# A change to a kernel

A Trainium2 kernel in raw Bass. Each change is traced through the code before it is run; then its result is given, and at the end why.

## The inputs

From the reference program:

~~~python
kernel_name = 'mk_decoder_preln_d2_seqx_r8_105e98'
~~~

The reference program's inputs, by name, type and shape:

~~~text
x: float32 [16, 128, 256]
ctx_1024: float32 [16, 128, 128]
mask_BxS2_bf1: bool [16, 128]
L0_attn_Wqkv: float32 [768, 256]
L0_attn_Wout: float32 [256, 256]
L0_xattn_Wq: float32 [256, 2048]
L0_xattn_Wk: float32 [128, 2048]
L0_xattn_Wv: float32 [128, 2048]
L0_xattn_Wo: float32 [2048, 256]
L0_xattn_gq: float32 [128]
L0_xattn_gk: float32 [128]
L0_ffn_router_weight: float32 [8, 256]
L0_ffn_sh_gate: float32 [1024, 256]
L0_ffn_sh_up: float32 [1024, 256]
L0_ffn_sh_down: float32 [256, 1024]
L0_ffn_r_gate: float32 [128, 256]
L0_ffn_r_up: float32 [128, 256]
L0_ffn_r_down: float32 [256, 128]
L1_attn_Wq: float32 [256, 256]
L1_attn_bq: float32 [256]
L1_attn_Wk: float32 [256, 64]
L1_attn_bk: float32 [64]
L1_attn_Wv: float32 [256, 64]
L1_attn_bv: float32 [64]
L1_attn_Wo: float32 [256, 256]
L1_attn_bo: float32 [256]
L1_xattn_Wq: float32 [256, 2048]
L1_xattn_Wk: float32 [128, 1024]
L1_xattn_Wv: float32 [128, 1024]
L1_xattn_Wo: float32 [2048, 256]
L1_ffn_gate_w: float32 [1024, 256]
L1_ffn_up_w: float32 [1024, 256]
L1_ffn_down_w: float32 [256, 1024]
~~~

## The kernel

This version passes the check below. Parts that the changes do not touch are left out, as marked.

~~~python
import numpy as np
import concourse.bass as bass
from concourse import mybir
from contextlib import ExitStack
F32 = mybir.dt.float32
BF16 = mybir.dt.bfloat16
F32R = mybir.dt.float32r
I32 = mybir.dt.int32
HIGH_BITS = -(1 << 12)
ALU = mybir.AluOpType
ACT = mybir.ActivationFunctionType
AX = mybir.AxisListType
P = 128
BATCHES = 16
PARTS = ((0, 0), (0, 1), (1, 0))
EMBED = 256
EC = EMBED // P
LN_EPS = 1e-5
NEG = -1e30
def nonneg(count):
    return max(count, 0) if isinstance(count, int) else count
class Chain:
    def __init__(self, engine, sem, per):
        self.engine, self.sem, self.per = engine, sem, per
# ... lines 25 to 42 left out
class Core:
    def __init__(self, nc, ctx):
# ... lines 45 to 48 left out
        self.rstd = ctx.enter_context(nc.sbuf_tensor("rstd", [P, BATCHES], F32))
# ... lines 50 to 57 left out
        self.grouped_columns = ctx.enter_context(nc.sbuf_tensor("grouped_columns", [P, 3 * EC + 8], F32))
# ... lines 59 to 61 left out
        self.region = [ctx.enter_context(nc.sbuf_tensor("weights_even", [P, 10240], F32)), None]
        self.banks = [ctx.enter_context(nc.psum_tensor(f"bank{n}", [P, 512], F32)) for n in range(8)]
        self.semaphores = [[ctx.enter_context(nc.semaphore(f"layer_{parity}_{k}")) for k in range(SEMAPHORES)]
                           for parity in ("even", "odd")]
        self.x_loaded = [ctx.enter_context(nc.semaphore(f"x_loaded_{c}")) for c in range(4)]
        self.weights_loaded = [ctx.enter_context(nc.semaphore(f"weights_loaded_{n}")) for n in range(6)]
# ... lines 68 to 71 left out
class Layer:
    def __init__(self, core, n, name, ctx):
        self.parity, self.used = n % 2, 0
        self.core, self.nc, self.name, self.ctx = core, core.nc, name, ctx
        self.h = self.sbuf("h", [P, EMBED], F32)
        self.hT = self.sbuf("hT", [P, EC, P], F32)
# ... lines 78 to 81 left out
        self.hT_filled = self.sem("hT_filled")
        self.hT_ready = self.sem("hT_ready")
        self.y_filled = self.sem("y_filled")
        self.x_updated = self.sem("x_updated")
        self.tail_chain = self.sem("tail_chain")
    def sbuf(self, name, shape, dtype=F32):
        return self.ctx.enter_context(self.nc.sbuf_tensor(f"{self.name}_{name}", shape, dtype))
    def sem(self, name):
        self.used += 1
        return self.core.semaphores[self.parity][self.used - 1]
    def clear_last_layers_semaphores(self, sp):
        last = [s.num for s in self.core.semaphores[1 - self.parity]]
# ... lines 94 to 99 left out
    def dve_normalise(self, dve, b):
        dve.wait_ge(self.hT_filled, nonneg(b))
# ... lines 102 to 104 left out
    def pe_transpose_h(self, pe, b, bank):
# ... lines 106 to 109 left out
        last.then_inc(self.hT_filled, 1)
    def act_copy_hT(self, act, b, bank):
        act.wait_ge(self.hT_filled, b + 1)
        act.activation(self.hT[:, :, :], bank[:, 0:EMBED].rearrange("p (c t) -> p c t", c=EC),
                       ACT.Copy).then_inc(self.hT_ready, 1)
# ... lines 115 to 127 left out
class Statistics:
    def __init__(self, layer, name, batches):
        self.core, self.batches = layer.core, batches
# ... lines 131 to 134 left out
    def dve(self, dve, first, k=1):
        core, columns = self.core, slice(first, first + self.batches)
# ... lines 137 to 144 left out
        dve.tensor_scalar(core.mean[:, columns].unsqueeze(2), self.mean_var[:, :, 0:1], 1.0, None, ALU.mult)
        dve.tensor_scalar(core.variance[:, columns].unsqueeze(2), self.mean_var[:, :, 1:2], LN_EPS, None, ALU.add)\
           .then_inc(self.variance_ready, 1)
    def pool_rstd(self, pool, first, k=1):
        core, columns = self.core, slice(first, first + self.batches)
        pool.wait_ge(self.variance_ready, k)
        pool.tensor_tensor(core.rstd[:, columns], core.variance[:, columns], core.minus_half[:, 0:self.batches],
# ... lines 152 to 154 left out
def setup(nc, core, x_dram, ident_dram, weights, dram):
    with ExitStack() as ctx:
        layer = Layer(core, 1, "setup", ctx)
# ... lines 158 to 162 left out
        def _(sp):
            for c in range(CHUNKS):
                batches = slice(c * CHUNK, (c + 1) * CHUNK)
                sp.dma_start(core.x[:, :].rearrange("p (b e) -> p b e", b=BATCHES)[:, batches, :],
                             x_dram[batches].rearrange("b p e -> p b e")).then_inc(core.x_loaded[c], 16)
                if c == 0:
                    sp.dma_start(core.ident[:, :], ident_dram).then_inc(ident_loaded, 16)
                    load_weights(sp, core, 0, weights[0])
# ... lines 171 to 183 left out
        def _(act):
            act.wait_ge(ident_loaded, 16)
            act.activation(core.ident_bf[:, :], core.ident[:, :], ACT.Copy)
            act.activation(core.minus_ident_bf[:, :], core.ident[:, :], ACT.Copy, scale=-1.0)
# ... lines 188 to 191 left out
def load_weights(sp, core, n, dram, places=None, parts=2):
    columns = dram.shape[1]
    for k in range(parts):
        a, e = columns * k // parts, columns * (k + 1) // parts
        place = places[k] if places else core.region[n % 2][:, a:e]
        sp.dma_start(place[:, 0:e - a], dram[:, a:e], max_dma_last_dim=8192)\
          .then_inc(core.weights_loaded[n], 16)
    return parts
WEIGHT_PARTS = 2
# ... lines 201 to 203 left out
def batch_there(b):
    return not isinstance(b, int) or 0 <= b < BATCHES
def causal_attention(nc, core, dram, weights, next_weights, high_weights, low_weights):
    HEADS, D = 16, 16
    SLOTS = 4
    PER = HEADS // SLOTS
    SCALE = float(D) ** -0.5
# ... lines 211 to 214 left out
    with ExitStack() as ctx:
        layer = Layer(core, n, "causal", ctx)
        sem, sbuf = layer.sem, layer.sbuf
        region = core.region[n]
        at = 0
        def place(columns, pattern=None, **sizes):
            nonlocal at
            part = region[:, at:at + columns]
# ... lines 223 to 230 stand in the diff
        parity = constants[:, 2 * D + P:]
# ... lines 232 to 238 stand in the diff
        kT = [place(EC * P, "p (c t) -> p c t", c=EC) for s in range(2)]
        values = [sbuf(f"values{s}", [P, HEADS, TILE]) for s in range(2)]
        maxima = [sbuf(f"maxima{s}", [P, SLOTS, PER], BF16) for s in range(2)]
        probs = place(SLOTS * PER * P, "p (g x) -> p g x", g=SLOTS)
# ... lines 243 to 249 stand in the diff
        bank_h, bank_qk, bank_qkT = core.banks[5:8]
        constants_loaded, constants_ready = sem("constants_loaded"), sem("constants_ready")
        qk_filled, qk_read, qk_ready = sem("qk_filled"), sem("qk_read"), sem("qk_ready")
        qkT_filled, q_bf_ready, q_own_ready = sem("qkT_filled"), sem("q_bf_ready"), sem("q_own_ready")
        k_ready, k_bf_ready = sem("k_ready"), sem("k_bf_ready")
        v_filled, v_ready = sem("v_filled"), sem("v_ready")
        scores_filled, max_ready, maxima_masked = sem("scores_filled"), sem("max_ready"), sem("maxima_masked")
        mask_laid = sem("mask_laid")
# ... lines 258 to 264 stand in the diff
        def chunk_at_end_of(t):
# ... lines 266 to 271 stand in the diff
            for t in range(-2, 2):
                step(t, t % 2)
            for t in range(2, BATCHES - 3, 2):
                step(t, 0)
# ... lines 276 to 284 left out
        def _(pool):
# ... lines 286 to 293 left out
            def mask_maxima(b, s, pair):
                for j in range(2):
# ... lines 296 to 299 left out
                    with nc.allow_low_precision("the maximum only shifts a softmax's exponents"):
                        pool.tensor_tensor(masked_maxima[g][:, :, :],
                                           maxima[s][:, g, :].unsqueeze(2).to_broadcast([P, PER, P]),
                                           later.unsqueeze(1).to_broadcast([P, PER, P]), ALU.subtract)\
                            .then_inc(maxima_masked, 1)
            def take_low(b):
                pool.wait_ge(weights_high, b + 1)
                pool.tensor_tensor(slice_of(low_weights, b), slice_of(to_split, b),
                                   slice_of(high_weights, b).bitcast(F32), ALU.subtract).then_inc(weights_low, 1)
# ... lines 309 to 315 left out
                if batch_there(t - 2) and not left_to_next(t - 2):
                    layer.pool_rstd(pool, t - 2, STATISTICS_STEPS)
                if chunk_at_end_of(t) is not None:
                    chunk_statistics.pool_rstd(pool, CHUNK * chunk_at_end_of(t), chunk_at_end_of(t))
# ... lines 320 to 349 stand in the diff
                for j in range(2):
                    g = 2 * pair + j
                    act.wait_ge(scoresT_filled, SLOTS * b + g + 1)
                    act.activation(probs[:, g, :], bank_scoresT[j][:, :], ACT.Exp, scale=SCALE)\
# ... lines 354 to 360 left out
            def copy_values(b, s):
                act.wait_ge(constants_ready, 2)
                act.wait_ge(v_filled, b + 1)
                act.wait_ge(out_filled, nonneg(HEADS * (b - 1)))
                act.activation(values[s][:, :, 0:D], bank_h[:, 0:EMBED].rearrange("p (h d) -> p h d", h=HEADS),
# ... lines 366 to 368 left out
                act.wait_ge(out_turned, nonneg(b))
                act.activation(outT, bank_out.rearrange("p (m q) -> p m q", m=PER), ACT.Copy).then_inc(outT_ready, 1)
            def take_high(b):
                if b == 0:
# ... lines 373 to 386 stand in the diff
                    lay_mask(t + 1, 0)
                if batch_there(t):
                    exponentials(t, 0)
                if batch_there(t + 1):
# ... lines 391 to 403 left out
        def _(dve):
            heads_step = Chain(dve, heads_chain, 1)
            tail_step = Chain(dve, layer.tail_chain, STATISTICS_STEPS)
            def multiply_by_tables(b):
                dve.wait_ge(constants_loaded, 16)
                dve.wait_ge(qk_filled, b + 1)
                source = bank_qk.rearrange("p (h x i) -> p h x i", x=2, i=HALF)
                with_sin = qk_sin.rearrange("p (h x i) -> p h x i", x=2, i=HALF)
                dve.tensor_tensor(qk_cos.rearrange("p (h d) -> p h d", d=D), bank_qk.rearrange("p (h d) -> p h d", d=D),
# ... lines 413 to 430 left out
            def normalise_heads(b):
# ... lines 432 to 435 left out
                dve.wait_ge(headsT_filled, nonneg(b))
# ... lines 437 to 439 left out
            def update_x(b):
                dve.wait_ge(layer.y_filled, b + 1)
                dve.tensor_tensor(core.batch_x(b), core.batch_x(b), bank_qk[:, 0:EMBED], ALU.add)\
                   .then_inc(layer.x_updated, 1)
            def statistics(b):
# ... lines 445 to 454 stand in the diff
                    update_x(t - 2)
                if batch_there(t + 1):
                    row_maxima(t + 1, 1 - s, 0)
                if batch_there(t - 2) and not left_to_next(t - 2):
# ... lines 459 to 467 left out
                if chunk_at_end_of(t) is not None:
                    dve.wait_ge(core.x_loaded[chunk_at_end_of(t)], 16)
                    chunk_statistics.dve(dve, CHUNK * chunk_at_end_of(t), chunk_at_end_of(t))
# ... lines 471 to 477 stand in the diff
                if pair == 0:
                    if isinstance(b, int) and b == 0:
                        pe.wait_ge(constants_ready, 2)
                    pe.wait_ge(q_bf_ready, b + 1)
# ... lines 482 to 490 left out
                for c in range(EC):
                    for j in range(2):
                        rows = of_slot(2 * pair + j)
                        last = pe.matmul(bank_scores[j][:, 2 * c * P:2 * (c + 1) * P], qT_bf[s][rows, c, :],
                                         kT_bf[s][rows, c, :, :], start=False, stop=(c == EC - 1),
# ... lines 496 to 507 left out
            def scores_transposed(b, s, pair):
                if pair == 0:
                    pe.wait_ge(q_own_ready, b + 1)
                    pe.wait_ge(k_ready, b + 1)
                for c in range(EC):
                    for j in range(2):
                        rows = of_slot(2 * pair + j)
                        last = pe.matmul(bank_scoresT[j][:, 2 * c * P:2 * (c + 1) * P], kT[s][rows, c, :],
                                         q_own[s][rows, c, :, :], start=False, stop=(c == EC - 1),
# ... lines 517 to 525 left out
                        h = m // 2 * (HEADS // EC) + g * 2 + m % 2
                        pe.matmul(bank_out[g * TILE:(g + 1) * TILE, m * P:(m + 1) * P], values[s][:, h, :],
                                  probs[:, g, m * P:(m + 1) * P], start=True, stop=True).then_inc(out_filled, 1)
            def turn(bank, source, filled):
# ... lines 530 to 553 stand in the diff
                        pe.wait_ge(v_ready, t + 1)
                    pe.wait_ge(layer.h_ready, t + 3)
                    turn(bank_h, layer.h[:, :], layer.hT_filled)
                if batch_there(t - 2):
                    pe.wait_ge(heads_ready, t - 1)
                    turn(bank_h[:, EMBED:2 * EMBED], heads[:, :, :].rearrange("p h d -> p (h d)"), headsT_filled)
                if batch_there(t + 1):
                    pe.wait_ge(qk_ready, t + 2)
                    pe.wait_ge(q_own_ready, nonneg(t + 1))
# ... lines 563 to 578 stand in the diff
                    scores(t + 1, 1 - s, 0)
                if batch_there(t):
                    scores_transposed(t, s, 1)
                if batch_there(t + 2):
# ... lines 583 to 600 left out
class Scratch:
    def __init__(self, layer, name, columns):
        blocks = columns // BLOCK
        self.columns, self.blocks = columns, blocks
        self.largest, self.scale, self.inverse = (layer.sbuf(f"{name}_{x}", [P, blocks])
                                                  for x in ("largest", "scale", "inverse"))
        self.scaled = layer.sbuf(f"{name}_scaled", [P, columns])
        self.rounder = layer.sbuf(f"{name}_rounder", [P, columns])
def dve_block_scale(dve, core, scratch):
    return dve.scalar_tensor_tensor(scratch.scale[:, :], scratch.largest[:, :], 1.0 / FP8_MAX,
                                    core.least_scale[:, 0:1].to_broadcast([P, scratch.blocks]), ALU.mult, ALU.max)
def dve_scale(dve, core, source, scratch, step, done):
# ... lines 613 to 615 left out
    step(dve.reciprocal(scratch.inverse[:, :], scratch.scale[:, :]))
# ... lines 617 to 623 left out
def pool_round(pool, scratch, out, step, done):
    step(pool.tensor_tensor(scratch.scaled[:, :], scratch.scaled[:, :], scratch.rounder[:, :], ALU.add))
    step(pool.tensor_tensor(scratch.scaled[:, :], scratch.scaled[:, :], scratch.rounder[:, :], ALU.subtract))
    pool.tensor_tensor(out.rearrange("p (b k) -> p b k", k=BLOCK),
                       scratch.scaled[:, :].rearrange("p (b k) -> p b k", k=BLOCK),
                       scratch.scale[:, :].unsqueeze(2).to_broadcast([P, scratch.blocks, BLOCK]), ALU.mult)\
# ... lines 630 to 648 left out
def normed_cross_attention(nc, core, dram, next_weights, high_weights, low_weights):
    HEADS, D = 16, P
# ... lines 651 to 654 left out
    with ExitStack() as ctx:
        layer = Layer(core, n, "cross1", ctx)
        sem, sbuf = layer.sem, layer.sbuf
        region = core.region_of_values
        wvT = region[:, 0:HEADS * P].rearrange("p (h c) -> p h c", h=HEADS)
        wo = region[:, HEADS * P:HEADS * (P + EMBED)].rearrange("p (h n) -> p h n", h=HEADS)
        work = sbuf("work", [P, 10 * PER * P])
        areas = [work[:, k * PER * P:(k + 1) * PER * P] for k in range(10)]
        qT, kT, probs = ([four(a) for a in areas[2 * k:2 * k + 2]] for k in range(3))
        q_copy, k_scaled, q_squares, k_squares = (four(a) for a in areas[6:10])
        probsT = [sbuf(f"{half}_probsT", [P, PER, P], F32R) for half in ("high", "low")]
# ... lines 666 to 669 left out
        high = [sbuf(f"high{s}", [P, EC + 1, P], F32R) for s in range(2)]
        low = [sbuf(f"low{s}", [P, EC + 1, P], F32R) for s in range(2)]
# ... lines 672 to 705 left out
        def _(sp):
            layer.clear_last_layers_semaphores(sp)
            def load(b, s):
                sp.wait_ge(context_low, nonneg(b - 1))
                sp.wait_ge(layer.hT_filled, nonneg(b - 1))
# ... lines 711 to 719 left out
        def _(pool):
# ... lines 721 to 743 left out
            def low_context(b, s):
                pool.wait_ge(context_high, b + 1)
                pool.tensor_tensor(context_halves[s][1][:, :], context[s][:, :],
                                   context_halves[s][0][:, :].bitcast(F32), ALU.subtract).then_inc(context_low, 1)
# ... lines 748 to 764 left out
        def _(act):
# ... lines 766 to 768 left out
            def copy_high(b, s):
                act.wait_ge(layer.hT_filled, b + 1)
# ... lines 771 to 782 left out
            def exponentials(i, x):
# ... lines 784 to 786 left out
                for j in range(PER):
                    last = act.activation(probs[x][:, j, :], bank_scores[:, j * P:(j + 1) * P], ACT.Exp,
                                          scale=q_rms[x][:, j:j + 1], bias=shift[x][:, j:j + 1],
# ... lines 790 to 795 left out
            def square_k(i):
                act.wait_ge(k_filled, i + 1)
                act.wait_ge(k_summed, nonneg(i))
                act.activation(k_squares, four(bank_k), ACT.Square, scale=float(D) ** -0.5).then_inc(k_squared, 1)
# ... lines 800 to 803 left out
            def copy_kT(i, x):
                act.wait_ge(kT_filled, i + 1)
                act.wait_ge(scores_filled, nonneg(i - 1))
                act.activation(kT[x], four(bank_kT), ACT.Copy, scale=gain[:, 0:1]).then_inc(kT_ready, 1)
# ... lines 808 to 838 left out
        def _(dve):
            def fused_lows(k):
                dve.wait_ge(fused_high, k + 1)
                dve.tensor_tensor(fused_weights(k, 1), fused_banks[k][:, :], fused_weights(k, 0).bitcast(F32),
                                  ALU.subtract).then_inc(fused_low, 1)
# ... lines 844 to 865 left out
            def make_low_heads(i, x):
                dve.wait_ge(heads_high, i + 1)
                dve.tensor_tensor(heads[x][1][:, :, :], four(bank_out), heads[x][0][:, :, :].bitcast(F32),
                                  ALU.subtract).then_inc(heads_low, 1)
# ... lines 870 to 881 left out
            def make_low(b, s):
                dve.wait_ge(high_ready, b + 1)
                dve.tensor_tensor(low[s][:, :, :], bank_kT[:, 0:EMBED + P].rearrange("p (c t) -> p c t", t=P),
                                  high[s][:, :, :].bitcast(F32), ALU.subtract).then_inc(halves_ready, 1)
# ... lines 886 to 931 left out
        def _(pe):
            pe.wait_ge(core.weights_loaded[n], 16 * WEIGHT_PARTS)
# ... lines 934 to 952 left out
            def add_halves(out, s, chunks, first_column, g):
                jobs = [(c, a, b) for c in chunks for a, b in PARTS]
                for k, (c, a, b) in enumerate(jobs):
                    at = first_column + c % EC * HEADS * D + g * PER * D
                    half = (high, low)[a][s]
# ... lines 958 to 1050 left out
INTER = 1024
# ... lines 1052 to 1054 left out
def job_source(weights, k, i):
    w, c, half = gate_up_job(k)
    at = w * EC * INTER + (4 * half + i) * EMBED + c * P
    return weights[:, at:at + P]
def job_target(split, k):
    w, c, half = gate_up_job(k)
    at = w * EC * INTER + c * INTER + half * 512
    return split[:, at:at + 512]
def masked_cross_attention(nc, core, dram, next_weights, quantised_h, split):
    HEADS, D = 16, P
    KV_HEADS = HEADS // 2
    SHARE = HEADS // KV_HEADS
    BOTH = 2
# ... lines 1068 to 1070 left out
    SCALE = float(D) ** -0.5
# ... lines 1072 to 1074 left out
    with ExitStack() as ctx:
        layer = Layer(core, n, "cross4", ctx)
        sem, sbuf = layer.sem, layer.sbuf
# ... lines 1078 to 1087 left out
        wo = weight(HEADS * EMBED, "p (h n) -> p h n", h=HEADS)
# ... lines 1089 to 1093 left out
        hT = [[sbuf(f"{half}_hT{s}", [P, EC, BOTH, P], F32R) for half in ("high", "low")] for s in range(2)]
# ... lines 1095 to 1120 left out
        bank_q, bank_h, bank_scores = core.banks[0], core.banks[1], core.banks[2:4]
# ... lines 1122 to 1126 left out
        turned_filled, turned_high, turned_low = sem("turned_filled"), sem("turned_high"), sem("turned_low")
# ... lines 1128 to 1154 left out
        def _(sp):
            layer.clear_last_layers_semaphores(sp)
            def load(p, s):
                sp.wait_ge(layer.hT_filled, nonneg(BOTH * (p - 1)))
# ... lines 1159 to 1221 left out
        def _(act):
            def normalise_h(b):
                act.wait_ge(h_shift_ready, 2 if b >= LEFT_BY_ONE else 1)
                act.wait_ge(layer.hT_filled, nonneg(b))
                act.activation(layer.h[:, :], core.batch_x(b), ACT.Identity, bias=core.column(h_shift, b),
                               scale=core.column(core.rstd, b)).then_inc(layer.h_ready, 1)
            normalise_h(0)
            def copy_hT(b, p, s, k):
                act.wait_ge(layer.hT_filled, b + 1)
                act.wait_ge(q_filled, nonneg(GROUPS * (p - 1)))
                act.wait_ge(scores_filled, nonneg(GROUPS * (p - 1)))
                act.activation(contextT[s][:, k, :], bank_h[:, EMBED:EMBED + P], ACT.Copy)
                act.activation(hT[s][0][:, :, k, :], bank_h[:, 0:EMBED].rearrange("p (c t) -> p c t", c=EC),
                               ACT.Copy).then_inc(high_ready, 1)
# ... lines 1236 to 1247 left out
            def exponentials(i, x):
# ... lines 1249 to 1251 left out
                for j in range(JOBS):
                    last = act.activation(probs[x][:, j, :], bank_scores[x][:, j * P:(j + 1) * P], ACT.Exp,
                                          scale=SCALE, bias=shift[x][:, j:j + 1], accum_out=sums[x][:, j:j + 1])
# ... lines 1255 to 1272 left out
            def normalise(q):
                act.wait_ge(normed_shift_ready, q + 1)
                act.wait_ge(h_scaled, nonneg(q))
                for k in range(BOTH):
                    last = act.activation(normed[:, k * EMBED:(k + 1) * EMBED], core.batch_x(BOTH * q + k),
                                          ACT.Identity, bias=normed_shift[:, k:k + 1],
                                          scale=core.column(core.rstd, BOTH * q + k))
                last.then_inc(normed_ready, 1)
            def copy_late_weights(jobs):
                act.wait_ge(q_filled, GROUPS * PAIRS)
                for k in jobs:
                    act.wait_ge(turned_filled, k + 1)
                    act.activation(job_target(split[0], k), core.banks[k][:, :], ACT.Copy).then_inc(turned_high, 1)
# ... lines 1286 to 1311 left out
        def _(dve):
# ... lines 1313 to 1338 left out
            def inverse_h(q):
# ... lines 1340 to 1342 left out
                dve.reciprocal(scratch_h.inverse[:, :], scratch_h.scale[:, :]).then_inc(h_scale_chain, 1)
# ... lines 1344 to 1357 left out
            def make_low_hT(b, s, k):
                dve.wait_ge(high_ready, b + 1)
                dve.tensor_tensor(hT[s][1][:, :, k, :], bank_h[:, 0:EMBED].rearrange("p (c t) -> p c t", c=EC),
                                  hT[s][0][:, :, k, :].bitcast(F32), ALU.subtract).then_inc(low_ready, 1)
            for k in range(FUSED):
                dve.wait_ge(fused_high, k + 1)
                dve.tensor_tensor(fused_weights(k, 1), core.banks[FUSED_BANKS[k]][:, :],
                                  fused_weights(k, 0).bitcast(F32), ALU.subtract).then_inc(fused_low, 1)
                if k in TURNED_AFTER:
                    make_low_hT(TURNED_AFTER.index(k), 0, TURNED_AFTER.index(k))
            def make_low_heads(i, x):
                dve.wait_ge(heads_high, i + 1)
                dve.tensor_tensor(heads[x][1][:, :, :], four(bank_out), heads[x][0][:, :, :].bitcast(F32),
                                  ALU.subtract).then_inc(heads_low, 1)
# ... lines 1372 to 1383 left out
            def scale_slice(b, k):
                if isinstance(b, int) and b == 0:
                    dve.wait_ge(core.weights_loaded[n + 1], 16 * WEIGHT_PARTS)
# ... lines 1387 to 1397 left out
            def make_low_late_weights():
                for k in range(TURNED_EARLY):
                    dve.wait_ge(turned_high, k + 1)
                    dve.tensor_tensor(job_target(split[1], k), core.banks[k][:, :], job_target(split[0], k).bitcast(F32),
                                      ALU.subtract).then_inc(turned_low, 1)
# ... lines 1403 to 1445 left out
        def _(pe):
            pe.wait_ge(core.weights_loaded[n], 16 * WEIGHT_PARTS)
# ... lines 1448 to 1565 left out
def gated_mlp(nc, core, dram, next_weights):
    n = 2
    INTER, EXPERTS = 1024, 8
    TILES = INTER // P + 1
    QUAD = 4
# ... lines 1571 to 1576 left out
    with ExitStack() as ctx:
        layer = Layer(core, n, "mlp", ctx)
        sem, sbuf = layer.sem, layer.sbuf
# ... lines 1580 to 1585 left out
        hT = [sbuf(f"{name}_hT", [P, EC, QUAD * P], F32R) for name in ("high", "low")]
# ... lines 1587 to 1593 left out
        gap, ratio, both, share, weight_half = (sbuf(f"router{k}", [P, QUAD]) for k in range(5))
        bank_h, bank_y = core.banks[0:2], core.banks[6:8]
# ... lines 1596 to 1623 left out
        def _(pool):
            def low_inner(i):
                pool.wait_ge(inner_high, i + 1)
                pool.wait_ge(tile_down, downs(i - 2))
                pool.tensor_tensor(halves[i % 2][1][:, :], inner[i % 2][:, :],
                                   halves[i % 2][0][:, :].bitcast(F32), ALU.subtract).then_inc(inner_low, 1)
# ... lines 1630 to 1643 left out
        def _(act):
            act.wait_ge(core.weights_loaded[n], 16 * WEIGHT_PARTS)
# ... lines 1646 to 1650 left out
            def high_h(q):
                for c in range(EC):
                    act.wait_ge(layer.hT_filled, EC * q + c + 1)
                    act.wait_ge(tile_filled, TILES * q)
                    act.activation(hT[0][:, c, :], bank_h[c][:, :], ACT.Copy).then_inc(high_ready, 1)
            def tanh_of_gate(i):
                act.wait_ge(tile_filled, i + 1)
                act.wait_ge(gated_ready, nonneg(i - 1))
                act.activation(tanh[i % 2][:, :], bank_gate[i % 2][:, :], ACT.Tanh, scale=0.5).then_inc(tanh_ready, 1)
# ... lines 1660 to 1668 left out
            def copy_strips(q):
                act.wait_ge(strips_filled, q + 1)
                act.wait_ge(logits_filled, q)
                act.activation(strip_logits[:, :], bank_h[0][0:STRIP, :], ACT.Copy).then_inc(strips_copied, 1)
# ... lines 1673 to 1689 left out
        def _(dve):
            share_step = Chain(dve, share_chain, 3)
            tail_step = Chain(dve, layer.tail_chain, STATISTICS_STEPS)
            def low_weights(k):
                dve.wait_ge(weights_high, k + 1)
                dve.tensor_tensor(of_tile(split_weights[1], k), of_tile(region, k),
                                  of_tile(split_weights[0], k).bitcast(F32), ALU.subtract).then_inc(weights_low, 1)
            def normalise(q, j):
                b = QUAD * q + j
                dve.wait_ge(layer.hT_filled, EC * q)
                if b >= LEFT_BY_ONE:
                    dve.wait_ge(left.rstd_ready, 1)
                dve.tensor_scalar(h[:, j, :], core.batch_x(b), core.column(core.mean, b), core.column(core.rstd, b),
                                  ALU.subtract, ALU.mult).then_inc(layer.h_ready, 1)
# ... lines 1704 to 1796 left out
        def _(pe):
            def turn_h(q):
                pe.wait_ge(routed_added, QUAD * q)
                for c in range(EC):
# ... lines 1801 to 1804 left out
                    last.then_inc(layer.hT_filled, 1)
# ... lines 1806 to 1869 left out
def grouped_attention(nc, core, dram, next_weights):
    n = 3
    HEADS, D = 32, 8
# ... lines 1873 to 1876 left out
    SCALE = float(D) ** -0.5
    VW = 2 * D
    TILE = 2 * VW
    with ExitStack() as ctx:
        layer = Layer(core, n, "grouped", ctx)
        sem, sbuf = layer.sem, layer.sbuf
        region = core.region[n % 2]
        wq, wk, wo = (region[:, k * EC * EMBED:(k + 1) * EC * EMBED].rearrange("p (c n) -> p c n", c=EC)
                      for k in range(3))
        wv = region[:, 3 * EC * EMBED:3 * EC * EMBED + EC * GROUPS * D].rearrange("p (c n) -> p c n", c=EC)
        columns = core.grouped_columns
# ... lines 1888 to 1895 left out
        qT_bf = [sbuf(f"qT_bf{s}", [P, EC, P], BF16) for s in range(2)]
        q_own = [sbuf(f"q_own{s}", [P, EC, PER, P]) for s in range(2)]
        kT = [sbuf(f"kT{s}", [P, EC, P]) for s in range(2)]
        kT_bf = [sbuf(f"kT_bf{s}", [P, EC, PER, P], BF16) for s in range(2)]
# ... lines 1900 to 1906 left out
        headsT = sbuf("headsT", [P, EC, P])
# ... lines 1908 to 1911 left out
        v_filled, wide_ready = sem("v_filled"), sem("wide_ready")
        q_filled, q_ready, q_bf_ready, q_own_ready = sem("q_filled"), sem("q_ready"), sem("q_bf_ready"), sem("q_own_ready")
        k_ready, k_bf_ready = sem("k_ready"), sem("k_bf_ready")
# ... lines 1915 to 1920 left out
        headsT_filled, headsT_ready = sem("headsT_filled"), sem("headsT_ready")
# ... lines 1922 to 1939 left out
        def _(pool):
# ... lines 1941 to 1949 left out
            def narrow_q(b, s):
                pool.wait_ge(q_ready, b + 1)
                pool.wait_ge(scores_filled, nonneg(GROUPS * (b - 1)))
                pool.tensor_tensor(qT_bf[s][:, :, :], qT[:, :, :],
                                   core.ones[:, 0:1].unsqueeze(2).to_broadcast([P, EC, P]), ALU.mult)\
                    .then_inc(q_bf_ready, 1)
            def narrow_own_keys(b, s):
                pool.wait_ge(k_ready, b + 1)
# ... lines 1958 to 1980 left out
        def _(act):
# ... lines 1982 to 1986 left out
            def copy_queries(b):
                act.wait_ge(core.constants_loaded, CONSTANTS)
                act.wait_ge(q_filled, b + 1)
                act.wait_ge(q_bf_ready, nonneg(b))
# ... lines 1991 to 2001 left out
            def copy_values(b, s):
                act.wait_ge(constants_ready, 2)
                act.wait_ge(v_filled, b + 1)
                act.wait_ge(layer.y_filled, nonneg(b - 2))
# ... lines 2006 to 2009 left out
            def copy_keys(b, s):
# ... lines 2011 to 2017 left out
                last.then_inc(k_ready, 1)
# ... lines 2019 to 2023 left out
            def copy_hT(b):
                act.wait_ge(layer.hT_filled, b + 1)
                act.wait_ge(v_filled, nonneg(b))
                act.activation(layer.hT[:, :, :], bank_misc[:, 0:EMBED].rearrange("p (c t) -> p c t", c=EC),
                               ACT.Copy).then_inc(layer.hT_ready, 1)
            def copy_headsT(b):
                act.wait_ge(headsT_filled, b + 1)
                act.wait_ge(layer.y_filled, nonneg(b))
                act.activation(headsT[:, :, :], bank_misc[:, EMBED:2 * EMBED].rearrange("p (c t) -> p c t", c=EC),
                               ACT.Copy).then_inc(headsT_ready, 1)
            def normalise(b):
                act.wait_ge(layer.hT_filled, nonneg(b))
                act.activation(layer.h[:, :], core.batch_x(b), ACT.Identity, bias=core.column(h_shift, b),
                               scale=core.column(core.rstd, b)).then_inc(layer.h_ready, 1)
# ... lines 2038 to 2148 left out
        def _(pe):
# ... lines 2150 to 2236 left out
            def project_heads(b):
                pe.wait_ge(headsT_ready, b + 1)
                y = bank_misc[:, 0:EMBED]
                for c in range(EC):
                    last = pe.matmul(y, headsT[:, c, :], wo[:, c, :], start=(c == 0), stop=(c == EC - 1))
                last.then_inc(layer.y_filled, 1)
# ... lines 2243 to 2281 left out
def mx_mlp(nc, core, dram, out, quantised_h, split):
    n = 5
    TILES = INTER // P
    HALVES = INTER // 512
    WEIGHT_JOBS = 3 * EC * INTER // 512
# ... lines 2287 to 2290 left out
    with ExitStack() as ctx:
        layer = Layer(core, n, "mx", ctx)
        sem, sbuf = layer.sem, layer.sbuf
        raw = core.region[n % 2]
# ... lines 2295 to 2297 left out
        hT = [sbuf(f"{name}_hT", [P, EC, P], F32R) for name in ("high", "low")]
# ... lines 2299 to 2307 left out
        bank_h, bank_turn, bank_y = core.banks[0], core.banks[5:7], core.banks[7]
# ... lines 2309 to 2366 left out
        def _(act):
            def normalise(b):
                act.wait_ge(shift_ready, 1)
                act.wait_ge(h_scaled, b - QUANTISED_AHEAD)
                act.activation(normed[:, :], core.batch_x(b), ACT.Identity, bias=core.column(shift, b),
                               scale=core.column(core.rstd, b)).then_inc(normed_ready, 1)
# ... lines 2373 to 2501 left out
        def _(pe):
# ... lines 2503 to 2552 left out
            def last_batch(s):
                half = TILES // HALVES
# ... lines 2555 to 2629 left out
def packed_weights(v):
    wqkv = v["L0_attn_Wqkv"]
    wq, wk, wv = wqkv.reshape(3, EMBED, EMBED)
# ... lines 2633 to 2647 left out
def build(nc, core_inputs, out):
    with ExitStack() as ctx:
        core = Core(nc, ctx)
        weights = [core_inputs[f"weights_{n}"] for n in range(6) if f"weights_{n}" in core_inputs]
# ... lines 2652 to 2658 left out
        with nc.sbuf_tensor("weights_odd_late", [P, 6144], F32) as core.region[1]:
            gated_mlp(nc, core, core_inputs, weights[3])
            grouped_attention(nc, core, core_inputs, weights[4])
            with nc.sbuf_tensor("quantised_h", [P, BATCHES * EMBED], F32) as quantised_h, \
                    nc.sbuf_tensor("late_high", [P, 2 * EC * INTER], F32R) as late_high, \
                    nc.sbuf_tensor("late_low", [P, 2 * EC * INTER], F32R) as late_low:
                split = [late_high, late_low]
# ... lines 2666 to 2691 left out
~~~

## The check

Each version is built for the chip and then run in the instruction-level simulator with its race detector on. The run must end, and the outputs must be finite and agree with the reference within bounds. A version can fail by a data race, a semaphore race, a deadlock, NaN or inf, wrong values, a read of memory that it has not written, or a refusal by the build. The simulator fills memory that was never written with NaN and refuses most reads of bytes that still belong to an earlier tile. The race detector takes semaphore waits and drains, with what follows from them, as order. Queue order serves between TensorE's matmuls and transposes, except in the row-tile case below; on another engine it does not order a compute instruction's write after an earlier compute instruction's read, whatever the distance. It also counts as data races, when nothing orders them, two engines on one PSUM bank and 32-partition quadrant, reads included; two matmuls from different row tiles of one tiling mode into one bank and quadrant; and two Pool instructions in which different Q7 cores both read or both write the same 16 partitions, the cores being counted from each operand's start partition. A wait on an engine's compute instruction covers its earlier compute instructions. Most reads of SBUF or PSUM bytes last written under another tensor's name are refused, padding included.

## Change 1, to the kernel above

~~~diff
--- before.py
+++ after.py
@@ -223,8 +223,12 @@
             at += columns
             assert at <= region.shape[1]
             return part.rearrange(pattern, **sizes) if pattern else part
-        wqk = place(EC * 2 * EMBED, "p (c n) -> p c n", c=EC)
-        wv, wo = (place(EC * EMBED, "p (c n) -> p c n", c=EC) for k in range(2))
+        WEIGHT_JOBS = EC * 4 * EMBED // 512
+        raw = place(EC * 4 * EMBED)
+        split = [sbuf(f"{name}_weights", [P, EC * 4 * EMBED], F32R) for name in ("high", "low")]
+        wqk = [w[:, 0:EC * 2 * EMBED].rearrange("p (c n) -> p c n", c=EC) for w in split]
+        wv, wo = ([w[:, k * EC * EMBED:(k + 1) * EC * EMBED].rearrange("p (c n) -> p c n", c=EC) for w in split]
+                  for k in (2, 3))
         constants = sbuf("constants", [P, dram["causal_constants"].shape[1]])
         cosine, sine = constants[:, 0:D], constants[:, D:2 * D]
         later = constants[:, 2 * D:2 * D + P]
@@ -232,7 +236,10 @@
         mask_qk = sbuf("mask_qk", [P, P], BF16)
         masked_maxima = [sbuf(f"masked_maxima{j}", [P, PER, P], BF16) for j in range(SLOTS)]
         qk_cos, qk_sin, qk = (place(2 * EMBED) for k in range(3))
-        hT = [layer.hT, place(EC * P, "p (c t) -> p c t", c=EC)]
+        turned = [[sbuf(f"{name}_turned{s}", [P, 2 * EMBED], F32R) for name in ("high", "low")] for s in range(2)]
+        hT = [[half[:, 0:EMBED].rearrange("p (c t) -> p c t", c=EC) for half in turned[s]] for s in range(2)]
+        headsT = [[half[:, EMBED:2 * EMBED].rearrange("p (c t) -> p c t", c=EC) for half in turned[s]]
+                  for s in range(2)]
         qT_bf = [sbuf(f"qT_bf{s}", [P, EC, P], BF16) for s in range(2)]
         kT_bf = [sbuf(f"kT_bf{s}", [P, EC, 2, P], BF16) for s in range(2)]
         q_own = [place(EC * 2 * P, "p (c h t) -> p c h t", c=EC, h=2) for s in range(2)]
@@ -243,7 +250,6 @@
         outT = place(PER * P, "p (m q) -> p m q", m=PER)
         reciprocal = sbuf("reciprocal", [P, HEADS])
         heads = sbuf("heads", [P, HEADS, D])
-        headsT = sbuf("headsT", [P, EC, P])
         SLICE = SPLIT_COLUMNS // BATCHES
         to_split = core.region[n + 1]
         bank_scores, bank_scoresT, bank_out = core.banks[0:2], core.banks[2:4], core.banks[4]
@@ -258,7 +264,9 @@
         scoresT_filled, probs_ready = sem("scoresT_filled"), sem("probs_ready")
         out_filled, outT_ready, out_turned = sem("out_filled"), sem("outT_ready"), sem("out_turned")
         heads_chain, heads_ready = sem("heads_chain"), sem("heads_ready")
-        headsT_filled, headsT_ready = sem("headsT_filled"), sem("headsT_ready")
+        headsT_filled = sem("headsT_filled")
+        own_high, own_low = sem("own_high"), sem("own_low")
+        turned_high, turned_low = sem("turned_high"), sem("turned_low")
         weights_high, weights_low = sem("weights_high"), sem("weights_low")
         chunk_statistics = Statistics(layer, "chunk", CHUNK)
         block = ctx.enter_context(nc.Block())
@@ -266,6 +274,10 @@
             return t + 2 if t + 2 in range(1, CHUNKS) else None
         def begins(b):
             return isinstance(b, int) and b < 2
+        def turned_in(t):
+            return slice(0 if batch_there(t + 2) else EMBED, 2 * EMBED if batch_there(t - 2) else EMBED)
+        def turned_by(t):
+            return t + 3
         def slice_of(tensor, b):
             return tensor[:, bass.ds(b * SLICE, SLICE)]
         def batches(engine, step):
@@ -320,30 +332,33 @@
             batches(pool, step)
         @block.scalar
         def _(act):
-            def copy_hT(b, s):
-                act.wait_ge(layer.hT_filled, b + 1)
-                act.wait_ge(v_filled, nonneg(b - 1))
-                act.activation(hT[s][:, :, :], bank_h[:, 0:EMBED].rearrange("p (c t) -> p c t", c=EC),
-                               ACT.Copy).then_inc(layer.hT_ready, 1)
-            def copy_headsT(b):
-                act.wait_ge(headsT_filled, b + 1)
-                act.wait_ge(layer.y_filled, nonneg(b))
-                act.activation(headsT[:, :, :], bank_h[:, EMBED:2 * EMBED].rearrange("p (c t) -> p c t", c=EC),
-                               ACT.Copy).then_inc(headsT_ready, 1)
-            turned = bank_qkT.rearrange("p (x c t) -> p x c t", x=2, c=EC)
+            act.wait_ge(core.weights_loaded[n], 16 * WEIGHT_PARTS)
+            for k in range(WEIGHT_JOBS):
+                columns = slice(512 * k, 512 * (k + 1))
+                act.activation(split[0][:, columns], raw[:, columns], ACT.Copy).then_inc(own_high, 1)
+            def copy_turned(t, s):
+                if batch_there(t + 2):
+                    act.wait_ge(layer.hT_filled, t + 3)
+                if batch_there(t - 2):
+                    act.wait_ge(headsT_filled, t - 1)
+                act.wait_ge(v_filled, min(nonneg(t + 1), BATCHES))
+                act.wait_ge(layer.y_filled, nonneg(t - 3))
+                act.activation(turned[s][0][:, turned_in(t)], bank_h[:, turned_in(t)], ACT.Copy)\
+                   .then_inc(turned_high, 1)
+            qkT = bank_qkT.rearrange("p (x c t) -> p x c t", x=2, c=EC)
             def narrow_queries_and_own_keys(b, s):
                 act.wait_ge(constants_loaded, 16)
                 act.wait_ge(qkT_filled, b + 1)
                 act.wait_ge(scores_filled, nonneg(SLOTS * (b - 1)))
                 for h in range(2):
-                    last = act.activation(kT_bf[s][:, :, h, :], turned[:, 1], ACT.Copy, scale=parity[:, h:h + 1])
+                    last = act.activation(kT_bf[s][:, :, h, :], qkT[:, 1], ACT.Copy, scale=parity[:, h:h + 1])
                 last.then_inc(k_bf_ready, 1)
-                act.activation(qT_bf[s][:, :, :], turned[:, 0], ACT.Copy).then_inc(q_bf_ready, 1)
+                act.activation(qT_bf[s][:, :, :], qkT[:, 0], ACT.Copy).then_inc(q_bf_ready, 1)
             def copy_keys_and_own_queries(b, s):
                 act.wait_ge(scoresT_filled, nonneg(SLOTS * (b - 1)))
-                act.activation(kT[s][:, :, :], turned[:, 1], ACT.Copy).then_inc(k_ready, 1)
+                act.activation(kT[s][:, :, :], qkT[:, 1], ACT.Copy).then_inc(k_ready, 1)
                 for h in range(2):
-                    last = act.activation(q_own[s][:, :, h, :], turned[:, 0], ACT.Copy, scale=parity[:, h:h + 1])
+                    last = act.activation(q_own[s][:, :, h, :], qkT[:, 0], ACT.Copy, scale=parity[:, h:h + 1])
                 last.then_inc(q_own_ready, 1)
             def exponentials(b, pair):
                 act.wait_ge(out_filled, nonneg(HEADS * b))
@@ -373,14 +388,8 @@
                     act.wait_ge(core.weights_loaded[n + 1], 16 * WEIGHT_PARTS)
                 act.activation(slice_of(high_weights, b), slice_of(to_split, b), ACT.Copy).then_inc(weights_high, 1)
             def step(t, s):
-                if batch_there(t + 2):
-                    if batch_there(t - 2):
-                        act.wait_ge(headsT_filled, t - 1)
-                    copy_hT(t + 2, s)
-                if batch_there(t - 2):
-                    if batch_there(t + 2):
-                        act.wait_ge(layer.hT_filled, t + 3)
-                    copy_headsT(t - 2)
+                if batch_there(t + 2) or batch_there(t - 2):
+                    copy_turned(t, s)
                 if batch_there(t + 1):
                     narrow_queries_and_own_keys(t + 1, 1 - s)
                 if batch_there(t + 1) and not begins(t + 1):
@@ -445,10 +454,21 @@
                 dve.wait_ge(layer.x_updated, b + 1)
                 tail_step.start(b)
                 layer.dve_statistics(dve, b, tail_step)
+            def low_turned(t, s):
+                dve.wait_ge(turned_high, turned_by(t))
+                dve.tensor_tensor(turned[s][1][:, turned_in(t)], bank_h[:, turned_in(t)],
+                                  turned[s][0][:, turned_in(t)].bitcast(F32), ALU.subtract).then_inc(turned_low, 1)
             layer.dve_normalise(dve, 0)
+            for k in range(WEIGHT_JOBS):
+                columns = slice(512 * k, 512 * (k + 1))
+                dve.wait_ge(own_high, k + 1)
+                dve.tensor_tensor(split[1][:, columns], raw[:, columns], split[0][:, columns].bitcast(F32),
+                                  ALU.subtract).then_inc(own_low, 1)
             def step(t, s):
                 if batch_there(t + 1):
                     add_turned(t + 1)
+                if batch_there(t + 2) or batch_there(t - 2):
+                    low_turned(t, s)
                 if batch_there(t):
                     row_maxima(t, s, 1)
                 if batch_there(t - 2):
@@ -471,7 +491,6 @@
             batches(dve, step)
         @block.tensor
         def _(pe):
-            pe.wait_ge(core.weights_loaded[n], 16 * WEIGHT_PARTS)
             def of_slot(g):
                 return slice(ROWS * g, ROWS * (g + 1))
             def scores(b, s, pair):
@@ -530,24 +549,25 @@
                 for c in range(source.shape[1] // P):
                     last = pe.transpose(bank[:, c * P:(c + 1) * P], source[:, c * P:(c + 1) * P], core.ident[:, :])
                 last.then_inc(filled, 1)
+            def three_products(out, inputs, weights):
+                for c in range(EC):
+                    for x, y in PARTS:
+                        last = pe.matmul(out, inputs[x][:, c, :], weights[y][:, c, :],
+                                         start=(c == 0 and (x, y) == PARTS[0]),
+                                         stop=(c == EC - 1 and (x, y) == PARTS[-1]))
+                return last
             def project_values(b, s):
-                pe.wait_ge(layer.hT_ready, b + 1)
-                for c in range(EC):
-                    last = pe.matmul(bank_h[:, 0:EMBED], hT[s][:, c, :], wv[:, c, :],
-                                     start=(c == 0), stop=(c == EC - 1))
-                last.then_inc(v_filled, 1)
-            def project_heads(b):
-                pe.wait_ge(headsT_ready, b + 1)
-                for c in range(EC):
-                    last = pe.matmul(bank_qk[:, 0:EMBED], headsT[:, c, :], wo[:, c, :],
-                                     start=(c == 0), stop=(c == EC - 1))
-                last.then_inc(layer.y_filled, 1)
+                if b == 0:
+                    pe.wait_ge(own_low, WEIGHT_JOBS)
+                three_products(bank_h[:, 0:EMBED], hT[s], wv).then_inc(v_filled, 1)
+            def project_heads(b, s):
+                three_products(bank_qk[:, 0:EMBED], headsT[s], wo).then_inc(layer.y_filled, 1)
             def project_queries_and_keys(b, s):
-                pe.wait_ge(layer.hT_ready, b + 1)
+                pe.wait_ge(turned_low, turned_by(b - 2))
+                if b == 0:
+                    pe.wait_ge(own_low, WEIGHT_JOBS // 2)
                 pe.wait_ge(qk_read, nonneg(b))
-                for c in range(EC):
-                    last = pe.matmul(bank_qk[:, :], hT[s][:, c, :], wqk[:, c, :], start=(c == 0), stop=(c == EC - 1))
-                last.then_inc(qk_filled, 1)
+                three_products(bank_qk[:, :], hT[s], wqk).then_inc(qk_filled, 1)
             def step(t, s):
                 if batch_there(t + 2):
                     if batch_there(t):
@@ -563,16 +583,14 @@
                     turn(bank_qkT, qk, qkT_filled)
                 if batch_there(t - 1):
                     weigh_values(t - 1, 1 - s)
+                if batch_there(t + 2) or batch_there(t - 2):
+                    pe.wait_ge(turned_low, turned_by(t))
                 if batch_there(t + 1):
-                    if batch_there(t + 2):
-                        pe.wait_ge(layer.hT_ready, t + 3)
-                    if batch_there(t - 2):
-                        pe.wait_ge(headsT_ready, t - 1)
                     project_values(t + 1, 1 - s)
                 if batch_there(t - 2):
                     if batch_there(t + 1):
                         pe.wait_ge(qk_read, t + 2)
-                    project_heads(t - 2)
+                    project_heads(t - 2, s)
                 if batch_there(t):
                     subtract_maxima(t, 1)
                 if batch_there(t + 1):
~~~

### Trace

**Step 1. The diff, in order.**
- Weights: `raw` takes 2048 columns of region 0. F32R tensors `high_weights` and `low_weights` (`split`) hold `wqk`, `wv` and `wo` as pairs.
- `turned[s][half]` is four F32R tensors of 512 columns, viewed as `hT[s]` and `headsT[s]`. The placed second hT and the sbuf `headsT` go.
- Semaphores: `headsT_ready` goes; `own_high`, `own_low`, `turned_high` and `turned_low` come.
- Helpers `turned_in` and `turned_by`.
- Scalar: a weight copy loop, `copy_turned`, and the rename `turned` to `qkT`.
- Vector: a weight subtraction loop and `low_turned`.
- Tensor: the `weights_loaded` wait goes, `three_products` comes, and waits move to `turned_low`.

**Step 2. Do the weight slices match?** EC*4*EMBED = 2048, so WEIGHT_JOBS = 4. `wqk` is 0:1024, `wv` (k=2) is 1024:1536 and `wo` (k=3) is 1536:2048. These are the offsets the old `place` calls gave. Jobs 0 and 1 cover `wqk`, so `own_low` 2 suffices for it; `own_low` 4 covers the rest. The old 2048 columns are unchanged, and the region loses 256 placed columns, so the region assert is no tighter.

**Step 3. Are the weights written before they are read?** Scalar waits `weights_loaded[n]`, writes `split[0]` and increments `own_high`. Vector waits `own_high` k+1, reads `raw` and `split[0]`, writes `split[1]` and increments `own_low`. Vector has no DMA wait of its own, but scalar's wait followed by `own_high` orders it. The removed tensor wait protected only the weights. Tensor now reads split tensors: `project_queries_and_keys(0)` waits `own_low` 2 and `project_values(0)` waits 4. `wo` is first read at t=2, after both.

**Step 4. Counts.** Each t from -2 to 17 has batch t+2 or t-2, so each step increments `turned_high` and `turned_low` once. After t=-2 the count is 1, after t=6 it is 9, and after t=17 it is 20, always t+3. For b=t+2, `turned_by(b - 2)` is t+3 as well. One engine increments each semaphore, so no other increment can meet a wait.

**Step 5. Column ranges.** t=-2 gives 0:256. t=2 gives 0:512. t=13 gives 0:512 and t=14 gives 256:512. Each half is written exactly where its batch exists. `copy_turned` waits `hT_filled` t+3 and `headsT_filled` t-1 under the same conditions, so no unwritten PSUM column is read.

**Step 6. Can scalar overwrite a slot still in use?** At t=6, slot 0 last held hT of batch 6 and headsT of batch 2, written at t=4. The tensor engine reads batch 6 in the query product at step 4 and in the value product at step 5. Scalar waits `v_filled` 7, which covers both. Heads 2 are read at step 4, and `y_filled` 3 covers them. Vector's read of the high half at t=4 precedes the tensor engine's `turned_low` 7, which precedes those increments. At t=16 the waits are `v_filled` 16 and `y_filled` 13, and heads 12 used slot 0 at t=14, so 13 is right. At t=-2 and t=-1 every count is 0 and the slots are fresh. The low half is written only after `turned_high`, so it inherits the same order.

**Step 7. Can two engines meet on `bank_h`?** The new access is vector's subtraction. The order is:
- transposes, then scalar's copy through `hT_filled` and `headsT_filled`;
- vector through `turned_high`;
- tensor engine's `project_values` behind `turned_low` t+3;
- scalar's `copy_values` behind `v_filled`.

For t=15 to 17 there is no value product, but the wait on `turned_low` t+3 is under `batch_there(t + 2) or batch_there(t - 2)`, outside the `batch_there(t + 1)` test. The turn at t=16 therefore comes after vector's t=15 read. At t=14 the heads turn has no printed `v_ready` wait beside `copy_values(14)`. What orders that pair lies in left-out lines; the diff removes only waits on scalar copies that precede it, and puts the stronger `turned_low` at the same place.

**Step 8. Can the new vector wait close a cycle?** `low_turned(t)` needs scalar's copy, which needs the turns of h(t+2) and heads(t-2).
- h_ready: `dve_normalise(0)` runs before the loop and serves t=-2, so step t must supply t+3 and h(t+2) comes from the previous step.
- heads_ready: the printed start of vector's step runs `add_turned`, `low_turned`, `row_maxima` and `update_x(t - 2)`. The last waits for `y_filled` t-1, so heads t-2 were normalised in an earlier step.
- `add_turned(t + 1)` stays ahead of `low_turned`, so the turn of qk is not blocked.
- `v_filled` t+1 comes from tensor step t-1.

`row_maxima(t, s, 1)` is now behind `low_turned`. `subtract_maxima(t, 1)`, which uses it through Pool's `mask_maxima`, comes after the turns on the tensor engine. No cycle appears.

**Step 9. Are operands legal?** `three_products` multiplies F32R by F32R, with N = 256 or 512 within one bank. `start` is set only on c=0 with (0,0), and `stop` only on the last. The value product's start clears bits over the whole bank, but columns 256:512 are already copied and not accumulating. `low_turned` has one PSUM and one SBUF input, and writes 4-byte data to SBUF. The weight subtraction has two SBUF inputs, both starting at partition 0. The three products omit only low times low, which is more precise than one rounded product.

**Step 10. Other waits and names.** Nothing printed in this layer still waits on `layer.hT_ready`. A leftover wait could only be in unseen lines. `qkT` replaces `turned` in each printed use. `columns` is local in both blocks. `bank_qk` keeps its `qk_read` wait; the call site's lines around `project_queries_and_keys` are left out and unchanged.

**Step 11. Space and semaphores.** `split` adds 16 KiB, `turned` 8 KiB, and `headsT` gives back 1 KiB, so 23 KiB per partition. The total cannot be formed, since region 1 and the next layer's split tensors are unseen. Three more semaphores are taken from a list of length `SEMAPHORES`, also unseen. Both are open risks of a build refusal.

**Step 12. Weighing.** No race, stall or wrong index was found. The riskiest new access is vector's read of `bank_h` in `low_turned`; it is closed by `pe.wait_ge(turned_low, turned_by(t))` ahead of `project_values`. The remaining doubt is build space or the semaphore list. The forecast is a pass.

Verdict before the run: it passes the check (chance of passing: 82 in 100).

### Result

The version passed the check. It also gave the right result on a Trainium2 chip.

## Why change 1 passed

A near version failed with a data race:

~~~text
PsumBankConflict: PSUM bank conflict (core 0): DVE READ(bank5) and the earlier Activation READ(bank5) both use PSUM bank 5, partitions 0-31, and nothing orders them: the earlier instruction is Activation instruction #48 and engine DVE is only synchronized with Activation instructions through #47.
Prior Instruction I-483 : ACT Activation wait:S[layer_even_3]>=0 out=[dt.float32r@causal_high_headsT_set:[[256, 128], [1, 256]]] in=[dt.float32@bank5_set+256:[[512, 128], [1, 256]], 0, 1, 0] func=ActivationFunctionType.Copy  update:S[layer_even_30]++1
[cut]
~~~

From that version to this one (the hunks that bear on the fault; 6 others are left out):

~~~diff
--- before.py
+++ after.py
@@ -273,4 +275,8 @@
         def begins(b):
             return isinstance(b, int) and b < 2
+        def turned_in(t):
+            return slice(0 if batch_there(t + 2) else EMBED, 2 * EMBED if batch_there(t - 2) else EMBED)
+        def turned_by(t):
+            return t + 3
         def slice_of(tensor, b):
             return tensor[:, bass.ds(b * SLICE, SLICE)]
@@ -331,15 +337,14 @@
                 columns = slice(512 * k, 512 * (k + 1))
                 act.activation(split[0][:, columns], raw[:, columns], ACT.Copy).then_inc(own_high, 1)
-            def copy_hT(b, s):
-                act.wait_ge(layer.hT_filled, b + 1)
-                act.wait_ge(v_filled, nonneg(b - 1))
-                act.activation(hT[s][0][:, :, :], bank_h[:, 0:EMBED].rearrange("p (c t) -> p c t", c=EC),
-                               ACT.Copy).then_inc(layer.hT_ready, 1)
-            def copy_headsT(b):
-                act.wait_ge(headsT_filled, b + 1)
-                act.wait_ge(layer.y_filled, nonneg(b))
-                act.activation(headsT[0][:, :, :], bank_h[:, EMBED:2 * EMBED].rearrange("p (c t) -> p c t", c=EC),
-                               ACT.Copy).then_inc(headsT_ready, 1)
-            turned = bank_qkT.rearrange("p (x c t) -> p x c t", x=2, c=EC)
+            def copy_turned(t, s):
+                if batch_there(t + 2):
+                    act.wait_ge(layer.hT_filled, t + 3)
+                if batch_there(t - 2):
+                    act.wait_ge(headsT_filled, t - 1)
+                act.wait_ge(v_filled, min(nonneg(t + 1), BATCHES))
+                act.wait_ge(layer.y_filled, nonneg(t - 3))
+                act.activation(turned[s][0][:, turned_in(t)], bank_h[:, turned_in(t)], ACT.Copy)\
+                   .then_inc(turned_high, 1)
+            qkT = bank_qkT.rearrange("p (x c t) -> p x c t", x=2, c=EC)
             def narrow_queries_and_own_keys(b, s):
                 act.wait_ge(constants_loaded, 16)
@@ -384,12 +389,6 @@
                 act.activation(slice_of(high_weights, b), slice_of(to_split, b), ACT.Copy).then_inc(weights_high, 1)
             def step(t, s):
-                if batch_there(t + 2):
-                    if batch_there(t - 2):
-                        act.wait_ge(headsT_filled, t - 1)
-                    copy_hT(t + 2, s)
-                if batch_there(t - 2):
-                    if batch_there(t + 2):
-                        act.wait_ge(layer.hT_filled, t + 3)
-                    copy_headsT(t - 2)
+                if batch_there(t + 2) or batch_there(t - 2):
+                    copy_turned(t, s)
                 if batch_there(t + 1):
                     narrow_queries_and_own_keys(t + 1, 1 - s)
@@ -456,12 +455,8 @@
                 tail_step.start(b)
                 layer.dve_statistics(dve, b, tail_step)
-            def low_hT(b, s):
-                dve.wait_ge(layer.hT_ready, b + 1)
-                dve.tensor_tensor(hT[s][1][:, :, :], bank_h[:, 0:EMBED].rearrange("p (c t) -> p c t", c=EC),
-                                  hT[s][0][:, :, :].bitcast(F32), ALU.subtract).then_inc(hT_low_ready, 1)
-            def low_headsT(b):
-                dve.wait_ge(headsT_ready, b + 1)
-                dve.tensor_tensor(headsT[1][:, :, :], bank_h[:, EMBED:2 * EMBED].rearrange("p (c t) -> p c t", c=EC),
-                                  headsT[0][:, :, :].bitcast(F32), ALU.subtract).then_inc(headsT_low_ready, 1)
+            def low_turned(t, s):
+                dve.wait_ge(turned_high, turned_by(t))
+                dve.tensor_tensor(turned[s][1][:, turned_in(t)], bank_h[:, turned_in(t)],
+                                  turned[s][0][:, turned_in(t)].bitcast(F32), ALU.subtract).then_inc(turned_low, 1)
             layer.dve_normalise(dve, 0)
             for k in range(WEIGHT_JOBS):
@@ -473,8 +468,6 @@
                 if batch_there(t + 1):
                     add_turned(t + 1)
-                if batch_there(t + 2):
-                    low_hT(t + 2, s)
-                if batch_there(t - 2):
-                    low_headsT(t - 2)
+                if batch_there(t + 2) or batch_there(t - 2):
+                    low_turned(t, s)
                 if batch_there(t):
                     row_maxima(t, s, 1)
~~~

The place most easily broken is `bank_h`. Scalar copies both transposes out of it, and Vector now reads it too for the low halves.

In the near version scalar issued `copy_hT(t + 2, s)` and then `copy_headsT(t - 2)`, while `low_hT` waited only for `layer.hT_ready` at b + 1, met by the first copy. The message's prior instruction reads `bank5_set+256`, writes `causal_high_headsT_set` and waits for `>=0`. That fits `copy_headsT(0)` at t=2, Activation instruction #48. DVE is ordered only through #47, likely `copy_hT(4, 0)`. Its own instruction is cut; it is likely `low_hT(4, 0)`. The columns are disjoint and both accesses are reads, yet the check's rule and the Trainium skill's page on PSUM count any two engines in one bank and quadrant.

Here one activation over `turned_in(t)` covers both halves, and `dve.wait_ge(turned_high, turned_by(t))` stands before Vector's single read, so at t=2 the count 5 covers all of scalar's reads of that step's transposes. `pe.wait_ge(turned_low, turned_by(t))` then holds `project_values` until Vector has read, and `copy_values` follows through `v_filled`.

The trace in hindsight. The forecast was right. Step 7 decided it: it orders scalar's copy, Vector's subtraction, the value product and `copy_values` on `bank_h`. It does not say that two separate scalar copies would have left a read against a read unordered, which is what the near version shows. The count t+3 recounts correctly, 5 at t=2 and 20 at t=17, and the space is 16 + 8 - 1 = 23 KiB. Step 7's remark on the heads turn at t=14 and step 11's doubts on space and `SEMAPHORES` rested on left-out lines. The pass settles the build doubts and, for the simulator, the t=14 order, without showing which line gives it.

To carry over. When a second engine starts reading a PSUM bank and quadrant that another engine empties in several instructions, check that its wait covers the last of them, or that those it does not cover wait for its read, even where both only read and the columns are disjoint.
